# Router-row gathers of the expert stage: completion semaphores and the number of gathers in flight

A Trainium2 kernel in raw Bass, reviewed for correctness before it was run.

## The reference

~~~python
import numpy as np
import jax
import jax.numpy as jnp
def _softmax(x, axis=-1):
    return jax.nn.softmax(x, axis=axis)
def _gelu(x):
    return jax.nn.gelu(x, approximate=True)
def _silu(x):
    return jax.nn.silu(x)
def _sigmoid(x):
    return jax.nn.sigmoid(x)
def _layernorm(x, axis=-1, eps=1e-05):
    m = jnp.mean(x, axis=axis, keepdims=True)
    v = jnp.var(x, axis=axis, keepdims=True)
    return (x - m) / jnp.sqrt(v + eps)
def _scatter_add(tgt, idx, src, axis=0):
    return tgt.at[idx].add(src)
def _segment_sum(src, seg, n):
    return jax.ops.segment_sum(src, seg, n)
kernel_name = 'mk_gps_d1_gnn_r8_88f187'
def setup_inputs(seed: int=0):
    np.random.seed(seed)
    _w = jnp.asarray
    def _rec_inputs():
        import jax
        import jax.numpy as jnp
        _gk = jax.random.key(seed)
        x = -0.0006008 + 1.001 * jax.random.normal(jax.random.fold_in(_gk, 1), (12500, 256), jnp.float32)
        _s = jax.random.randint(jax.random.fold_in(_gk, 2), (100000,), 0, 12500, jnp.int32)
        _d = jax.random.randint(jax.random.fold_in(_gk, 3), (100000,), 0, 12500, jnp.int32)
        _loop = jnp.arange(12500, dtype=jnp.int32)
        src = jnp.concatenate([_s, _d, _loop])
        dst = jnp.concatenate([_d, _s, _loop])
        _o = jnp.argsort(dst, stable=True)
        src = src[_o]
        dst = dst[_o]
        return (x, src, dst)
    x, src, dst = _rec_inputs()
    def _L0_gnn_setup():
        import jax, jax.numpy as jnp
        import numpy as np
        N_NODES = 1250
        N_EDGES = 40000
        D_IN = 256
        D_OUT = 256
        key = jax.random.key(seed)
        k1, k2, k3, k4 = jax.random.split(key, 4)
        x = jax.random.normal(k1, (N_NODES, D_IN), dtype=jnp.float32)
        edge_index = jax.random.randint(k2, (2, N_EDGES), 0, N_NODES, dtype=jnp.int64)
        weight = jax.random.normal(k3, (2 * D_IN, D_OUT), dtype=jnp.float32) / np.sqrt(2 * D_IN)
        bias = jax.random.normal(k4, (D_OUT,), dtype=jnp.float32)
        return {'x': x, 'edge_index': edge_index, 'weight': weight, 'bias': bias}
    _L0_gnn_all = _L0_gnn_setup()
    _L0_gnn_in = {k: v for k, v in _L0_gnn_all.items() if k in ('weight', 'bias')}
    del _L0_gnn_all
    def _L0_mix_setup():
        import jax, jax.numpy as jnp
        import numpy as np
        HEADS = 8
        DIM_HEAD = 64
        EPS = 1e-05
        def _inst_norm_lastdim(t):
            mu = jnp.mean(t, axis=-1, keepdims=True)
            var = jnp.mean(jnp.square(t - mu), axis=-1, keepdims=True)
            return (t - mu) * jax.lax.rsqrt(var + EPS)
        key = jax.random.key(seed)
        k1, k2, k3, k4 = jax.random.split(key, 4)
        b, n, dim = (4, 1024, 256)
        inner = HEADS * DIM_HEAD
        x = jax.random.normal(k1, (b, n, dim), dtype=jnp.float32)
        Wqkv = jax.random.normal(k2, (3 * inner, dim), dtype=jnp.float32) * (1.0 / np.sqrt(dim))
        Wout = jax.random.normal(k3, (dim, inner), dtype=jnp.float32) * (1.0 / np.sqrt(inner))
        bout = jax.random.normal(k4, (dim,), dtype=jnp.float32) * 0.01
        return {'x': x, 'Wqkv': Wqkv, 'Wout': Wout, 'bout': bout}
    _L0_mix_all = _L0_mix_setup()
    _L0_mix_in = {k: v for k, v in _L0_mix_all.items() if k in ('Wqkv', 'Wout', 'bout')}
    del _L0_mix_all
    def _L0_ffn_setup():
        import jax, jax.numpy as jnp
        import numpy as np
        B, N, D = (16, 512, 256)
        NUM_EXPERTS, TOP_K, HEADS = (4, 2, 4)
        N_EDGES = 131072
        LN_EPS = 1e-05
        def _layernorm(x, g, b):
            mu = x.mean(-1, keepdims=True)
            var = ((x - mu) ** 2).mean(-1, keepdims=True)
            return (x - mu) * jax.lax.rsqrt(var + LN_EPS) * g + b
        def _forward(x, edge_index, W_gat, att_src, att_dst, b_gat, ln_gamma, ln_beta, W1, b1, W2, b2):
            Bc, Nc, Dc = x.shape
            M = Bc * Nc
            x_flat = x.reshape(M, Dc)
            h = (x_flat @ W_gat).reshape(M, HEADS, NUM_EXPERTS)
            loops = jnp.arange(M, dtype=edge_index.dtype)
            src = jnp.concatenate([edge_index[0], loops])
            dst = jnp.concatenate([edge_index[1], loops])
            a_src = (h * att_src).sum(-1)
            a_dst = (h * att_dst).sum(-1)
            e = jax.nn.leaky_relu(a_src[src] + a_dst[dst], negative_slope=0.2)
            e_max = jax.ops.segment_max(e, dst, num_segments=M)
            ee = jnp.exp(e - e_max[dst])
            denom = jax.ops.segment_sum(ee, dst, num_segments=M)
            alpha = ee / (denom[dst] + 1e-16)
            msg = h[src] * alpha[:, :, None]
            agg = jax.ops.segment_sum(msg, dst, num_segments=M).reshape(M, HEADS * NUM_EXPERTS) + b_gat
            scores = _layernorm(agg, ln_gamma, ln_beta).reshape(M, HEADS, NUM_EXPERTS).mean(1)
            scores = scores.reshape(Bc, Nc, NUM_EXPERTS)
            topk_s, topk_i = jax.lax.top_k(scores, TOP_K)
            w = jax.nn.softmax(topk_s, axis=-1)
            out = jnp.zeros_like(x)
            for ei in range(NUM_EXPERTS):
                g = jnp.where(topk_i == ei, w, 0.0).sum(-1)
                hh = jax.nn.gelu(x @ W1[ei] + b1[ei], approximate=False)
                out = out + g[..., None] * (hh @ W2[ei] + b2[ei])
            return out
        key = jax.random.key(seed)
        ks = jax.random.split(key, 8)
        s = 0.05
        return {'x': jax.random.normal(ks[0], (B, N, D), jnp.float32), 'W_gat': jax.random.normal(ks[1], (D, HEADS * NUM_EXPERTS), jnp.float32) * s, 'att_src': jax.random.normal(ks[2], (HEADS, NUM_EXPERTS), jnp.float32) * s, 'att_dst': jax.random.normal(ks[3], (HEADS, NUM_EXPERTS), jnp.float32) * s, 'b_gat': jnp.zeros((HEADS * NUM_EXPERTS,), jnp.float32), 'ln_gamma': jnp.ones((HEADS * NUM_EXPERTS,), jnp.float32), 'ln_beta': jnp.zeros((HEADS * NUM_EXPERTS,), jnp.float32), 'W1': jax.random.normal(ks[4], (NUM_EXPERTS, D, 2 * D), jnp.float32) * s, 'b1': jnp.zeros((NUM_EXPERTS, 2 * D), jnp.float32), 'W2': jax.random.normal(ks[5], (NUM_EXPERTS, 2 * D, D), jnp.float32) * s, 'b2': jnp.zeros((NUM_EXPERTS, D), jnp.float32), 'edge_index': jax.random.randint(ks[6], (2, N_EDGES), 0, B * N, jnp.int32)}
    _L0_ffn_all = _L0_ffn_setup()
    _L0_ffn_in = {k: v for k, v in _L0_ffn_all.items() if k in ('W_gat', 'att_src', 'att_dst', 'b_gat', 'ln_gamma', 'ln_beta', 'W1', 'b1', 'W2', 'b2', 'edge_index')}
    del _L0_ffn_all
    return {'x': x, 'src': src, 'dst': dst, 'L0_gnn_weight': _L0_gnn_in['weight'], 'L0_gnn_bias': _L0_gnn_in['bias'], 'L0_mix_Wqkv': _L0_mix_in['Wqkv'], 'L0_mix_Wout': _L0_mix_in['Wout'], 'L0_mix_bout': _L0_mix_in['bout'], 'L0_ffn_W_gat': _L0_ffn_in['W_gat'], 'L0_ffn_att_src': _L0_ffn_in['att_src'], 'L0_ffn_att_dst': _L0_ffn_in['att_dst'], 'L0_ffn_b_gat': _L0_ffn_in['b_gat'], 'L0_ffn_ln_gamma': _L0_ffn_in['ln_gamma'], 'L0_ffn_ln_beta': _L0_ffn_in['ln_beta'], 'L0_ffn_W1': _L0_ffn_in['W1'], 'L0_ffn_b1': _L0_ffn_in['b1'], 'L0_ffn_W2': _L0_ffn_in['W2'], 'L0_ffn_b2': _L0_ffn_in['b2'], 'L0_ffn_edge_index': _L0_ffn_in['edge_index']}
def reference(x, src, dst, L0_gnn_weight, L0_gnn_bias, L0_mix_Wqkv, L0_mix_Wout, L0_mix_bout, L0_ffn_W_gat, L0_ffn_att_src, L0_ffn_att_dst, L0_ffn_b_gat, L0_ffn_ln_gamma, L0_ffn_ln_beta, L0_ffn_W1, L0_ffn_b1, L0_ffn_W2, L0_ffn_b2, L0_ffn_edge_index):
    import jax
    import jax.numpy as jnp
    def _L0_gnn_ref(x, edge_index, weight, bias):
        import jax, jax.numpy as jnp
        import numpy as np
        N_NODES = 1250
        N_EDGES = 40000
        D_IN = 256
        D_OUT = 256
        n = x.shape[0]
        src, dst = (edge_index[0], edge_index[1])
        summed = jax.ops.segment_sum(x[src], dst, num_segments=n)
        deg = jax.ops.segment_sum(jnp.ones_like(src, dtype=x.dtype), dst, num_segments=n)
        agg = summed / jnp.maximum(deg, 1.0)[:, None]
        out = jnp.concatenate([x, agg], axis=-1) @ weight
        out = out / jnp.linalg.norm(out, axis=-1, keepdims=True)
        return out + bias
    def _L0_mix_ref(x, Wqkv, Wout, bout):
        import jax, jax.numpy as jnp
        import numpy as np
        HEADS = 8
        DIM_HEAD = 64
        EPS = 1e-05
        def _inst_norm_lastdim(t):
            mu = jnp.mean(t, axis=-1, keepdims=True)
            var = jnp.mean(jnp.square(t - mu), axis=-1, keepdims=True)
            return (t - mu) * jax.lax.rsqrt(var + EPS)
        b, n, dim = x.shape
        qkv = jnp.einsum('bnc,fc->bnf', x, Wqkv)
        q, k, v = jnp.split(qkv, 3, axis=-1)
        def to_heads(t):
            return t.reshape(b, n, HEADS, DIM_HEAD).transpose(0, 2, 1, 3)
        q, k, v = (to_heads(q), to_heads(k), to_heads(v))
        k = _inst_norm_lastdim(k)
        v = _inst_norm_lastdim(v)
        dots = jnp.einsum('bhnd,bhne->bhde', k, v)
        out = jnp.einsum('bhnd,bhde->bhne', q, dots) / n
        out = out.transpose(0, 2, 1, 3).reshape(b, n, HEADS * DIM_HEAD)
        return jnp.einsum('bnf,cf->bnc', out, Wout) + bout
    def _L0_ffn_ref(x, W_gat, att_src, att_dst, b_gat, ln_gamma, ln_beta, W1, b1, W2, b2, edge_index):
        import jax, jax.numpy as jnp
        import numpy as np
        B, N, D = (16, 512, 256)
        NUM_EXPERTS, TOP_K, HEADS = (4, 2, 4)
        N_EDGES = 131072
        LN_EPS = 1e-05
        def _layernorm(x, g, b):
            mu = x.mean(-1, keepdims=True)
            var = ((x - mu) ** 2).mean(-1, keepdims=True)
            return (x - mu) * jax.lax.rsqrt(var + LN_EPS) * g + b
        def _forward(x, edge_index, W_gat, att_src, att_dst, b_gat, ln_gamma, ln_beta, W1, b1, W2, b2):
            Bc, Nc, Dc = x.shape
            M = Bc * Nc
            x_flat = x.reshape(M, Dc)
            h = (x_flat @ W_gat).reshape(M, HEADS, NUM_EXPERTS)
            loops = jnp.arange(M, dtype=edge_index.dtype)
            src = jnp.concatenate([edge_index[0], loops])
            dst = jnp.concatenate([edge_index[1], loops])
            a_src = (h * att_src).sum(-1)
            a_dst = (h * att_dst).sum(-1)
            e = jax.nn.leaky_relu(a_src[src] + a_dst[dst], negative_slope=0.2)
            e_max = jax.ops.segment_max(e, dst, num_segments=M)
            ee = jnp.exp(e - e_max[dst])
            denom = jax.ops.segment_sum(ee, dst, num_segments=M)
            alpha = ee / (denom[dst] + 1e-16)
            msg = h[src] * alpha[:, :, None]
            agg = jax.ops.segment_sum(msg, dst, num_segments=M).reshape(M, HEADS * NUM_EXPERTS) + b_gat
            scores = _layernorm(agg, ln_gamma, ln_beta).reshape(M, HEADS, NUM_EXPERTS).mean(1)
            scores = scores.reshape(Bc, Nc, NUM_EXPERTS)
            topk_s, topk_i = jax.lax.top_k(scores, TOP_K)
            w = jax.nn.softmax(topk_s, axis=-1)
            out = jnp.zeros_like(x)
            for ei in range(NUM_EXPERTS):
                g = jnp.where(topk_i == ei, w, 0.0).sum(-1)
                hh = jax.nn.gelu(x @ W1[ei] + b1[ei], approximate=False)
                out = out + g[..., None] * (hh @ W2[ei] + b2[ei])
            return out
        return _forward(x, edge_index, W_gat, att_src, att_dst, b_gat, ln_gamma, ln_beta, W1, b1, W2, b2)
    edge_index = jnp.stack([src, dst])
    xn = _layernorm(x, axis=-1)
    x = x + _L0_gnn_ref(xn, edge_index, L0_gnn_weight, L0_gnn_bias) + _L0_mix_ref(xn[None], L0_mix_Wqkv, L0_mix_Wout, L0_mix_bout)[0]
    x = x + _L0_ffn_ref(_layernorm(x, axis=-1)[None], L0_ffn_W_gat, L0_ffn_att_src, L0_ffn_att_dst, L0_ffn_b_gat, L0_ffn_ln_gamma, L0_ffn_ln_beta, L0_ffn_W1, L0_ffn_b1, L0_ffn_W2, L0_ffn_b2, L0_ffn_edge_index)[0]
    return x
_drawn_inputs = setup_inputs
def setup_inputs(seed=0):
    import zlib
    import numpy as np
    out = dict(_drawn_inputs(seed))
    spreads = {'L0_ffn_b_gat': (0.0, 0.1),
     'L0_ffn_ln_gamma': (1.0, 0.2),
     'L0_ffn_ln_beta': (0.0, 0.1),
     'L0_ffn_b1': (0.0, 0.1),
     'L0_ffn_b2': (0.0, 0.1)}
    factors = {'L0_mix_bout': 2.777, 'L0_ffn_att_src': 2.732, 'L0_ffn_att_dst': 5.257}
    for name, (base, spread) in spreads.items():
        noise = np.random.default_rng([zlib.crc32(name.encode()), seed]).standard_normal(out[name].shape)
        drawn = base * np.exp(spread * noise) if base else spread * noise
        out[name] = jnp.asarray(drawn.astype(out[name].dtype))
    for name, factor in factors.items():
        out[name] = (out[name] * factor).astype(out[name].dtype)
    return out
~~~

## The kernel before

This version passed the check below.

Parts that the change does not touch are left out, as marked.

~~~python
import concourse.bass as bass
from concourse import mybir
from contextlib import ExitStack
f32 = mybir.dt.float32
i32 = mybir.dt.int32
bf16 = mybir.dt.bfloat16
ALU = mybir.AluOpType
ACT = mybir.ActivationFunctionType
AX = mybir.AxisListType
N, D = 12500, 256
NP = 125
NT = N // NP
NG = NT // 4
P = 128
EG = 212500
EF = 131072
GC = 1664
GJ = GC // P
FC = EF // P
HEADS, DH = 8, 64
INNER = HEADS * DH
NE = 4
RH = 4
ROW = 28
REC = 24
FAR = 16000.0
NEG = -1.0e30
MAGIC = 12582912.0
EPS = 1e-5
GU = 16
HU = GU // 2
SPANS = GC // GU
QUAD = 4
ID_BITS = 14
ID_MASK = (1 << ID_BITS) - 1
KEY_ONE = 1 << 30
AD_ROWS = EF + N + (P - NP) * NT
RES_ROWS = EF + 1 + P
LEVELS = 17
LANE_LEVELS = 10
W = 64
NB = FC // W
NBUF = 3
YR = 8
AR = 4
FT = 20
FG = NT // FT
NS = 2 * SPANS
MIX_AT = NT + 3
HISTS = FC // 8
POST_AT = 2 * SPANS + 4 - NT
SPANS_AT = SPANS - NT // 2
PLACES_AT = HISTS + 4
LN_TILES = -(-N // P)
LB = 14
LN_FIRST, LN_STEP = 28, 12
LN_BATCHES = LN_TILES // LB
LN_LEFT = N - (LN_TILES - 1) * P
def walk(eng, last, stages):
    on = lambda s: tuple(begin <= s - lag < end for lag, begin, end, _ in stages)
    def half(s, i):
        for works, (lag, _, _, emit) in zip(on(s), stages):
            if works:
                k = s - lag
                emit(k + i * 4, k // 2 + i * 2, k % 2, k // 2 % 2)
    s = 0
    while s < last:
        n = s
        while n + 4 <= last and all(on(n + u) == on(s) for u in range(4)):
            n += 4
        if n - s >= 8:
            with eng.Fori(0, (n - s) // 4) as i:
                for u in range(4):
                    half(s + u, i)
            s = n
        else:
            for u in range(4):
                half(s + u, 0)
            s += 4
def wait_after(eng, sem, value):
    if not (isinstance(value, int) and value <= 0):
        eng.wait_ge(sem, value)
def repeat(eng, count, body):
    with eng.If(count > 0):
        with eng.Fori(0, count) as i:
            body(i)
def to_all(row):
    return row.broadcast_to([P, row.shape[1]])
def along(a, n):
    return a.rearrange("p (m o) -> p m o", o=1).broadcast_to([a.shape[0], a.shape[1], n])
def row_of(a, n):
    return a.rearrange("(o f) -> o f", o=1).broadcast_to([NP, n])
def swaps_before(level):
    if level <= LANE_LEVELS:
        return 0
    home = LANE_LEVELS * (LANE_LEVELS + 1) // 2
    return home + sum(2 + (m - LANE_LEVELS) + LANE_LEVELS for m in range(LANE_LEVELS + 1, level))
def unit_after(b):
    t = int((b + 1) * 5.65) + 3
    return t if t % 4 < 2 else t + 4 - t % 4
def build(nc, x, src, dst, gnn_w, gnn_b, wqkv, wkv_t, wout_t, bout, w_gat, att_src, att_dst,
          b_gat, ln_g, ln_b, w1, b1, w2, b2, fedge, out):
    ctx = ExitStack()
    with ctx:
        sb = lambda name, shape, dt=f32: ctx.enter_context(nc.sbuf_tensor(name, shape, dt))
        pb = lambda name, shape, dt=f32: ctx.enter_context(nc.psum_tensor(name, shape, dt))
        sem = lambda name: ctx.enter_context(nc.semaphore(name))
        dram = lambda name, shape, dt=f32: nc.dram_tensor(name, shape, dt, kind="Internal").ap()
        xn_rows = dram("xn_rows", [N, D])
        sum_rows = dram("sum_rows", [2 * N + P, D + 1])
        x1_rows = dram("x1_rows", [NT, P, D])
        route_rows = dram("route_rows", [N, ROW])
        ad_rows = dram("ad_rows", [AD_ROWS, RH])
        rec_rows = dram("rec_rows", [RES_ROWS, REC])
        y_rows = dram("y_rows", [NT, P, NE * D])
        xn_turned = dram("xn_turned", [NT, P, 2 * NP])
        x2_turned = dram("x2_turned", [NT, P, 2 * NP])
        chunk_lo = dram("chunk_lo", [GC, 1])
        chunk_hi = dram("chunk_hi", [GC, 1])
        wide = sb("wide", [P, P + 1])
        ident, from_left = wide[:, 1:P + 1], wide[:, 0:P]
        above = sb("above", [P, P])
        iota_j = sb("iota_j", [P, P])
        iota_p = sb("iota_p", [P, 1])
        ones = sb("ones", [P, 1])
        neg_first = sb("neg_first", [P, NT])
        zeros_b = sb("zeros_b", [P, 512], bf16)
        eps_c = sb("eps_c", [P, 1])
        arena = sb("arena", [P, 8192])
        hi_e, lo_e, key_a, key_b = (arena[:, k * FC:(k + 1) * FC] for k in range(4))
        wkv = arena[:, 4096:6144].rearrange("p (k f) -> p k f", k=2)
        wq = arena[:, 6144:7168].rearrange("p (k f) -> p k f", k=4)
        wo = arena[:, 7168:8192].rearrange("p (k f) -> p k f", k=4)
        w1_sb = arena[:, 0:4096].rearrange("p (k e f) -> p k e f", k=2, e=NE)
        w2_sb = arena[:, 4096:8192].rearrange("p (e k f) -> p e k f", e=NE, k=4)
        idx = sb("idx", [P, FC], i32)
        keep = sb("keep", [P, FC])
        gap = sb("gap", [P, FC])
        first_i = sb("first_i", [P, 1], i32)
# ... lines 140 to 151 left out
        PS = [pb(f"PS{k}", [P, 512]) for k in range(8)]
        graph = ExitStack()
        gb = lambda name, shape, dt=f32: graph.enter_context(nc.sbuf_tensor(name, shape, dt))
# ... lines 155 to 167 left out
        flat = setup.enter_context(nc.sbuf_tensor("flat", [P, 18176], f32))[:]
# ... lines 169 to 194 left out
        with nc.Block() as block:
            @block.sync
            def _(sp):
                FULL = EG // (P * P) * P * P
# ... lines 199 to 223 left out
            @block.gpsimd
            def _(pool):
                nc.gpsimd.memset(wide[:], 0.0)
                nc.gpsimd.memset(above[:], 1.0)
# ... lines 228 to 232 left out
                nc.gpsimd.memset(end_i[:], EF).then_inc(s_const, 1)
                pool.wait_ge(s_const, 1)
                nc.gpsimd.affine_select(out=wide[:], in_=wide[:], compare_op=ALU.not_equal, fill=1.0, base=1,
                                        pattern=[[-1, P + 1]], channel_multiplier=1)
# ... lines 237 to 329 left out
        with ExitStack() as stage, nc.Block() as block:
            one = lambda name, shape, dt=f32: stage.enter_context(nc.sbuf_tensor(name, shape, dt))
            ev = lambda name: stage.enter_context(nc.semaphore(name))
# ... lines 333 to 342 left out
            AGAIN = PS[2]
# ... lines 344 to 357 left out
            TR = PS[0:2]
# ... lines 359 to 374 left out
            @block.gpsimd
            def _(pool):
                nc.gpsimd.iota(lane_no[:], [[0, 1]], base=0, channel_multiplier=1).then_inc(s_z, 1)
                nc.gpsimd.memset(zero4[:], 0.0).then_inc(s_z, 1)
                nc.gpsimd.memset(x_all[:, LN_TILES - 1, :], 0.0).then_inc(s_z, 1)
                for b in range(LN_BATCHES):
                    pool.wait_ge(s_rs, b + 1)
                    for j in range(b * LB, (b + 1) * LB):
                        nc.gpsimd.tensor_scalar(x_all[:, j, :], x_all[:, j, :], nm[:, j:j + 1], rs[:, j:j + 1],
                                                ALU.add, ALU.mult).then_inc(s_xo, 1)
                def add_again(count):
                    pool.wait_ge(s_xs, (LN_BATCHES + 1) * 16)
                    with pool.Fori(0, count) as c:
                        pool.wait_ge(s_ai, c * 16 + 16)
                        pool.sem_inc(s_gate, 1)
                        pool.indirect_dma_start(out=again_row[:, 0:D], out_offset=None, in_=xn_rows,
                                                in_offset=bass.IndirectOffsetOnAxis(ap=again_i[:, 0:1], axis=0)).then_inc(s_ar, 16)
                if_any(pool, chunks_again(pool), add_again)
            @block.sync
            def _(sp):
# ... lines 395 to 565 left out
        with ExitStack() as stage, nc.Block() as block:
            one = lambda name, shape, dt=f32: stage.enter_context(nc.sbuf_tensor(name, shape, dt))
            two = lambda name, shape, dt=f32: [one(f"{name}{u}", shape, dt) for u in range(2)]
            ev = lambda name: stage.enter_context(nc.semaphore(name))
# ... lines 570 to 587 left out
            SUM, XT, CNT, DT, KP, VP = PS[0], PS[1], PS[2], PS[3], PS[4:6], PS[6:8]
            UP, MP = PS[4:6], PS[6]
# ... lines 590 to 688 left out
            @block.gpsimd
            def _(pool):
                nc.gpsimd.iota(spare[:], [[1, NP]], base=EF, channel_multiplier=NP, allow_small_or_imprecise_dtypes=True).then_inc(s_sp, 1)
                for s in range(NS):
                    g, h, w = s // 2, s % 2, s // 2 % 2
                    pool.wait_ge(s_used[h], g + 1)
                    for q in range(HU):
                        pool.indirect_dma_start(out=rows[w][h][:, q, 0:D], out_offset=None, in_=xn_rows,
                                                in_offset=bass.IndirectOffsetOnAxis(ap=gsrc[:, s * HU + q:s * HU + q + 1], axis=0)
                                                ).then_inc(s_rows[w][(h * HU + q) // QUAD], 16)
                for t in range(NT):
                    pool.wait_ge(s_hc, t + 2)
                    pool.indirect_dma_start(out=ad_rows, out_offset=bass.IndirectOffsetOnAxis(ap=start_i[:, t:t + 1], axis=0),
                                            in_=ad_all[:, t, :], in_offset=None).then_inc(s_ads, 16)
            @block.vector
            def _(dve):
# ... lines 705 to 798 left out
                def residual(j, _, u, w):
# ... lines 800 to 802 left out
                    G, MX = GM[u][0:NP, 0:D], GM[u][0:NP, D:2 * D]
# ... lines 804 to 877 left out
            def _(pe):
# ... lines 879 to 916 left out
                    pe.wait_ge(s_vn, j + 3)
                    for q in range(4):
                        last = mm(DT[:, q * P:(q + 1) * P], v_sb[u][:, q * P:(q + 1) * P], k_sb[u][:, q * P:(q + 1) * P],
                                  start=False, stop=False)
                    last.then_inc(s_dt, 1)
                def count_nodes(i, _, u, w):
                    for h in range(2):
                        pe.wait_ge(s_oh, i * 2 + (h + 1))
                        for q in range(4 * h, 4 * h + 4):
                            last = mm(CNT[0:NT, 0:NP], oh_hi[:, q, :], oh_lo[:, q, :], start=False, stop=False)
                        last.then_inc(s_ohm, 1)
                def mixed(_, t, u, w):
                    zero(DT[:, :], P, 512, start=False, stop=True).then_inc(s_mixp, 1)
                    pe.wait_ge(s_mixd, 1)
                    for q in range(4):
                        last = mm(UP[q // 2][:, (q % 2) * D:(q % 2 + 1) * D], dt_sb[:, q, :], wo[:, q, :], start=True, stop=True)
                        if q % 2:
                            last.then_inc(s_mixp, 1)
                    pe.wait_ge(s_mixd, 3)
                    for k in range(2):
                        for q in range(4):
                            last = mm(MP[:, k * D:(k + 1) * D], wq[:, q, k * P:(k + 1) * P], u_sb[:, q, :], start=q == 0, stop=q == 3)
                    last.then_inc(s_mixp, 1)
                    pe.wait_ge(s_mixd, 4)
                def places(_, t, u, w):
                    zero(CNT[0:NT, 0:NP], NT, NP, start=False, stop=True).then_inc(s_plp, 1)
                    pe.wait_ge(s_pld, 1)
                    mm(CNT[0:NT, 511:512], above[0:NT, 0:NT], upto[:, NP - 1:NP], start=True, stop=True).then_inc(s_plp, 1)
                    pe.wait_ge(s_pld, 2)
                    nc.tensor.transpose(CNT[0:NP, P:P + NT], from_s[:], ident[0:NT, 0:NT])
                    nc.tensor.transpose(CNT[0:NP, P + NT:P + 2 * NT], last_s[:], ident[0:NT, 0:NT]).then_inc(s_plp, 1)
                def turn_mean(j, _, u, w):
                    pe.wait_ge(s_mean, j + 1)
                    pe.wait_ge(s_stc, j + 1)
                    for k in range(2):
                        last = nc.tensor.transpose(ST[:, k * NP:(k + 1) * NP], m_in[u][:, k * P:(k + 1) * P], ident[0:NP, 0:NP])
                    last.then_inc(s_st, 1)
                def linear(j, _, u, w):
                    G, MX = GM[u][0:NP, 0:D], GM[u][0:NP, D:2 * D]
                    pe.wait_ge(s_stc, j + 2)
                    pe.wait_ge(s_pl[u], (j - u) * 16 + 32)
                    wait_after(pe, s_x1, j)
                    for k in range(2):
                        xk = p_t[u][:, k * NP:(k + 1) * NP]
                        mm(G, xk, wg[:, k, :], start=k == 0, stop=False)
                        mm(G, s_t[u][:, k * NP:(k + 1) * NP], wg[:, 2 + k, :], start=False, stop=k == 1)
                    for k in range(2):
                        last = mm(MX, p_t[u][:, k * NP:(k + 1) * NP], mix[:, k, :], start=k == 0, stop=k == 1)
                    last.then_inc(s_lin, 1)
                def turn_x2(j, _, u, w):
                    pe.wait_ge(s_x2, j + 3)
                    pe.wait_ge(s_x2c, j + 1)
                    for k in range(2):
                        last = nc.tensor.transpose(X2[:, k * NP:(k + 1) * NP], x2[u][:, k * P:(k + 1) * P], ident[0:NP, 0:NP])
                    last.then_inc(s_x2p, 1)
                def router(j, _, u, w):
                    pe.wait_ge(s_x2c, j + 2)
                    pe.wait_ge(s_hc, j + 1)
                    for k in range(2):
                        last = mm(H[0:NP, 0:24], x2_t[u][:, k * NP:(k + 1) * NP], wr[:, k, :], start=k == 0, stop=k == 1)
                    last.then_inc(s_h, 1)
                walk(pe, POST_AT + NT + 7, [
                    (2, 0, NT, keys_values), (1, 0, NT, turn), (3, 0, NT, outer), (POST_AT + 2, 0, NT, linear),
                    (POST_AT + 1, 0, NT, turn_mean), (POST_AT + 4, 0, NT, turn_x2), (POST_AT + 5, 0, NT, router), (0, 0, HISTS, count_nodes),
                    (MIX_AT, 0, 1, mixed), (PLACES_AT, 0, 1, places), (0, 0, NS, sums)])
        graph.close()
        with ExitStack() as stage, nc.Block() as block:
            one = lambda name, shape, dt=f32: stage.enter_context(nc.sbuf_tensor(name, shape, dt))
            two = lambda name, shape, dt=f32: [one(f"{name}{u}", shape, dt) for u in range(2)]
            ev = lambda name: stage.enter_context(nc.semaphore(name))
            b1_sb, b2_b = one("b1_sb", [P, 16]), one("b2_b", [NP, NE * D])
            bg, lg, lb = one("bg", [NP, 16]), one("lg", [NP, 16]), one("lb", [NP, 16])
            first_e = one("first_e", [NP, 4, 4])
            x2g = two("x2g", [P, 2, 4, NP])
            hid = one("hid", [P, 16, 4 * NP])
            y_sb = two("y_sb", [P, NE * D])
            nb = [one(f"nb{q}", [P, W, ROW]) for q in range(NBUF)]
            ad = one("ad", [P, FC, RH])
            ad_first = one("ad_first", [P, ROW])
            m_run = two("m_run", [P, RH, W + 1])
            z3, dd = one("z3", [P, 3, RH, W]), one("dd", [P, 2, RH, W])
            msg = one("msg", [P, W, 20])
            rec = two("rec", [P, W, REC])
            ends, endt = one("ends", [P, 4, 20]), one("endt", [20, 4, P])
            fm, fx = one("fm", [20, P + 1]), one("fx", [20, P + 1])
            zc, dc = one("zc", [20, 3, P]), one("dc", [20, 2, P])
            back = one("back", [P, 2, 20])
            fix_i, put_i, fix = one("fix_i", [P, 1], i32), one("put_i", [P, 1], i32), one("fix", [P, REC])
            z4, d4 = one("z4", [P, 3, RH]), one("d4", [P, 2, RH])
            own, res = two("own", [NP, FT, ROW]), two("res", [P, FT, REC])
            zf, df = one("zf", [NP, 3, FT, RH]), one("df", [NP, 2, FT, RH])
            q5, q6 = one("q5", [NP, FT, 20]), one("q6", [NP, FT, 20])
            rden, agg, asq = one("rden", [NP, FT, 4]), one("agg", [NP, FT, 16]), one("asq", [NP, FT, 16])
            m4, v4 = one("m4", [NP, FT]), one("v4", [NP, FT])
            sc, sx, gt, eq = one("sc", [NP, FT, 4]), one("sx", [NP, FT, 4]), one("gt", [NP, FT, 4, 4]), one("eq", [NP, FT, 4, 4])
            rank = one("rank", [NP, FT, 4])
            gate = one("gate", [NP, NT, 4])
            y_in = [arena[:, q * NE * D:(q + 1) * NE * D] for q in range(YR)]
            x1_in = [hid[:].rearrange("p c n -> p (c n)")[:, q * D:(q + 1) * D] for q in range(YR)]
            acc = [one(f"acc{q}", [NP, D]) for q in range(AR)]
            HP, Y = PS[0:4], (PS[4:6], PS[6:8])
            s_pl = ev("s_pl")
            s_fe = ev("s_fe")
            s_adl = ev("s_adl")
            s_adf = ev("s_adf")
            s_nb = [ev(f"s_nb{q}") for q in range(NBUF)]
            s_nbf = ev("s_nbf")
            s_dif = ev("s_dif")
            s_ex = ev("s_ex")
            s_rec = ev("s_rec")
            s_recs = [ev(f"s_recs{u}") for u in range(2)]
            s_ends = ev("s_ends")
            s_endt = ev("s_endt")
            s_endc = ev("s_endc")
            s_endd = ev("s_endd")
            s_ende = ev("s_ende")
            s_fx = ev("s_fx")
            s_back = ev("s_back")
            s_fix = ev("s_fix")
            s_fixl = ev("s_fixl")
            s_fixd = ev("s_fixd")
            s_fixe = ev("s_fixe")
            s_fixed = ev("s_fixed")
            s_fixs = ev("s_fixs")
            s_own = ev("s_own")
            s_res = [ev(f"s_res{u}") for u in range(2)]
            s_mrg = ev("s_mrg")
            s_resd = ev("s_resd")
            s_rese = ev("s_rese")
            s_var = ev("s_varf")
            s_rt = ev("s_rtf")
            s_sx = ev("s_sx")
            s_sxe = ev("s_sxe")
            s_x2l = [ev(f"s_x2l{u}") for u in range(2)]
            s_hp = ev("s_hp")
            s_hid = ev("s_hid")
            s_y = ev("s_y")
            s_yc = ev("s_yc")
            s_ys = [ev(f"s_ys{u}") for u in range(2)]
            s_yl = [ev(f"s_yl{q}") for q in range(YR)]
            s_acc = ev("s_acc")
            s_out = [ev(f"s_out{q}") for q in range(AR)]
            batches_after = lambda t: [b for b in range(NB) if unit_after(b) == t]
            LAST = unit_after(NB - 1)
            assert LAST + 4 < NT and LAST // 4 == NG - 2
            @block.sync
            def _(sp):
                for to, of in ((b1_sb[:], b1), (b2_b[:], row_of(b2.rearrange("e f -> (e f)"), NE * D)), (bg[:], row_of(b_gat, 16)),
                               (lg[:], row_of(ln_g, 16)), (lb[:], row_of(ln_b, 16))):
                    sp.dma_start(to, of).then_inc(s_pl, 16)
                def load_group(g):
                    u = g % 2
                    if g >= 2:
                        sp.wait_ge(s_hp, (g - 1) * 16)
                    for i in range(4):
                        sp.dma_start(x2g[u][:, :, i, :], x2_turned[4 * g + i].rearrange("p (k n) -> p k n", k=2)).then_inc(s_x2l[u], 16)
                load_group(0)
                load_group(1)
                sp.wait_ge(s_ads, 16 * NT)
                sp.dma_start(ad[:], ad_rows[0:EF, :].rearrange("(p f) h -> p f h", p=P)).then_inc(s_adl, 16)
                for t in range(NT):
                    sp.wait_ge(s_yc, t + 1)
                    sp.dma_start(y_rows[t], y_sb[t % 2][:]).then_inc(s_ys[t % 2], 16)
                    for b in batches_after(t - 2):
                        sp.wait_ge(s_rec, b + 1)
                        sp.dma_start(rec_rows[0:EF, :].rearrange("(p f) c -> p f c", p=P)[:, b * W:(b + 1) * W, :],
                                     rec[b % 2][:]).then_inc(s_recs[b % 2], 16)
                    if t % 4 == 0 and t // 4 + 2 < NG:
                        load_group(t // 4 + 2)
                def final_loads(t):
                    q = t % YR
                    if t % FT == 0:
                        k = t // FT
                        if k >= 2:
                            sp.wait_ge(s_mrg, k - 1)
                        sp.dma_start(own[k % 2][:], route_rows[t * NP:(t + FT) * NP, :].rearrange("(t p) c -> p t c", p=NP)).then_inc(s_own, 16)
                    if t >= YR:
                        sp.wait_ge(s_acc, t - YR + 1)
                    sp.dma_start(y_in[q], y_rows[t]).then_inc(s_yl[q], 16)
                    sp.dma_start(x1_in[q], x1_rows[t]).then_inc(s_yl[q], 16)
                sp.wait_ge(s_y, NT)
                for u in range(2):
                    sp.wait_ge(s_ys[u], 16 * NT // 2)
                for t in range(YR):
                    final_loads(t)
                for t in range(NT):
                    sp.wait_ge(s_acc, t + 1)
                    sp.dma_start(out[t * NP:(t + 1) * NP, :], acc[t % AR][:]).then_inc(s_out[t % AR], 16)
                    if t + YR < NT:
                        final_loads(t + YR)
                for q in range(AR):
                    sp.wait_ge(s_out[q], 16 * NT // AR)
            @block.gpsimd
            def _(pool):
                nc.gpsimd.memset(first_e[:], 1.0).then_inc(s_fe, 1)
                pool.wait_ge(s_fe, 1)
                nc.gpsimd.affine_select(out=first_e[:], in_=first_e[:], compare_op=ALU.is_gt, fill=0.0, base=0,
                                        pattern=[[1, 4], [-1, 4]], channel_multiplier=0).then_inc(s_fe, 1)
                pool.indirect_dma_start(out=ad_first[:], out_offset=None, in_=route_rows,
                                        in_offset=bass.IndirectOffsetOnAxis(ap=first_i[:, 0:1], axis=0)).then_inc(s_adf, 16)
                for b in range(NB):
                    if b >= NBUF:
                        pool.wait_ge(s_nbf, b - NBUF + 1)
                    for c in range(W):
                        pool.indirect_dma_start(out=nb[b % NBUF][:, c, :], out_offset=None, in_=route_rows,
                                                in_offset=bass.IndirectOffsetOnAxis(ap=idx[:, b * W + c:b * W + c + 1], axis=0)
                                                ).then_inc(s_nb[b % NBUF], 16)
                for u in range(2):
                    pool.wait_ge(s_recs[u], 16 * NB // 2)
                pool.wait_ge(s_fix, 1)
                pool.indirect_dma_start(out=fix[:], out_offset=None, in_=rec_rows,
                                        in_offset=bass.IndirectOffsetOnAxis(ap=fix_i[:, 0:1], axis=0)).then_inc(s_fixl, 16)
                pool.wait_ge(s_fixed, 1)
                pool.indirect_dma_start(out=rec_rows, out_offset=bass.IndirectOffsetOnAxis(ap=put_i[:, 0:1], axis=0),
                                        in_=fix[:], in_offset=None).then_inc(s_fixs, 16)
                pool.wait_ge(s_fixs, 16)
                for t in range(NT):
                    k = t // FT
                    if t % FT == 0 and k >= 2:
                        pool.wait_ge(s_mrg, k - 1)
                    pool.indirect_dma_start(out=res[k % 2][:, t % FT, :], out_offset=None, in_=rec_rows,
                                            in_offset=bass.IndirectOffsetOnAxis(ap=end_i[:, t:t + 1], axis=0)).then_inc(s_res[k % 2], 16)
            @block.vector
            def _(dve):
                v = nc.vector
                by_head = lambda a: a.rearrange("p c (h e) -> p c h e", e=5)
                def leaky(a):
                    v.scalar_tensor_tensor(out=a, in0=a, scalar=0.2, in1=a, op0=ALU.mult, op1=ALU.max)
                def start_ad():
                    dve.wait_ge(s_adl, 16)
                    dve.wait_ge(s_adf, 16)
                    v.tensor_copy(ad[:, 0:1, :], ad_first[:, 24:28].rearrange("p (o h) -> p o h", o=1))
                    v.drain()
                    for h in range(RH):
                        v.tensor_tensor_scan(out=ad[:, :, h], data0=keep[:], data1=ad[:, :, h], initial=0.0, op0=ALU.mult, op1=ALU.add)
                    for u in range(2):
                        v.memset(m_run[u][:, :, 0:1], NEG)
                    v.drain()
                def scores(b):
                    at_b = slice(b * W, (b + 1) * W)
                    mr, of = m_run[b % 2], nb[b % NBUF]
                    dve.wait_ge(s_nb[b % NBUF], (b // NBUF + 1) * 16 * W)
                    if b:
                        v.tensor_copy(mr[:, :, 0:1], m_run[(b + 1) % 2][:, :, W:W + 1])
                        v.drain()
                    for h in range(RH):
                        v.tensor_tensor_scan(out=mr[:, h, 1:W + 1], data0=gap[:, at_b], data1=of[:, :, 20 + h],
                                             initial=mr[:, h, 0:1], op0=ALU.add, op1=ALU.max)
                    ad_b = ad[:, at_b, :].rearrange("p c h -> p h c")
                    v.tensor_tensor(z3[:, 0, :, :], of[:, :, 20:24].rearrange("p c h -> p h c"), ad_b, ALU.add)
                    v.drain()
                    v.tensor_tensor(z3[:, 1, :, :], mr[:, :, 0:W], ad_b, ALU.add)
                    v.tensor_tensor(z3[:, 2, :, :], mr[:, :, 1:W + 1], ad_b, ALU.add)
                    v.drain()
                    leaky(z3[:])
                    v.drain()
                    for k in range(2):
                        v.tensor_tensor(dd[:, k, :, :], z3[:, k, :, :], z3[:, 2, :, :], ALU.subtract)
                    v.drain()
                    v.tensor_scalar(dd[:], dd[:], 0.0, None, ALU.min).then_inc(s_dif, 1)
                def records(b):
                    at_b = slice(b * W, (b + 1) * W)
                    mr, of, to = m_run[b % 2], nb[b % NBUF], rec[b % 2]
                    if b >= 2:
                        dve.wait_ge(s_recs[b % 2], (b // 2) * 16)
                    v.tensor_copy(to[:, :, 20:24].rearrange("p c h -> p h c"), mr[:, :, 1:W + 1])
                    dve.wait_ge(s_ex, b + 1)
                    v.tensor_tensor(dd[:, 1, :, :], dd[:, 1, :, :],
                                    keep[:, at_b].rearrange("p (o c) -> p o c", o=1).broadcast_to([P, RH, W]), ALU.mult)
                    for h in range(RH):
                        last = v.tensor_tensor(msg[:, :, 5 * h:5 * h + 5], of[:, :, 5 * h:5 * h + 5], along(dd[:, 0, h, :], 5), ALU.mult)
                    last.then_inc(s_nbf, 1)
                    v.drain()
                    for k in range(20):
                        last = v.tensor_tensor_scan(out=to[:, :, k], data0=dd[:, 1, k // 5, :], data1=msg[:, :, k],
                                                    initial=rec[(b + 1) % 2][:, W - 1, k:k + 1] if b else 0.0, op0=ALU.mult, op1=ALU.add)
                    last.then_inc(s_rec, 1)
                h5 = lambda a: a.rearrange("p (h o) -> p h o", o=1).broadcast_to([P, RH, 5])
                def lane_ends():
                    at_end = rec[(NB - 1) % 2][:, W - 1:W, :]
                    e5 = lambda k: ends[:, k, :].rearrange("p (h e) -> p h e", e=5)
                    v.drain()
                    v.tensor_copy(e5(0), h5(rec[(NB - 1) % 2][:, W - 1, 20:24]))
                    v.tensor_copy(e5(1), h5(ad[:, FC - 1, :]))
                    v.tensor_copy(ends[:, 2:3, :], at_end[:, :, 0:20])
                    v.tensor_copy(ends[:, 3, :], lane[:, 4:5].broadcast_to([P, 20])).then_inc(s_ends, 1)
                    v.tensor_scalar(lane[:, 5:6], lane[:, 5:6], 1.0, None, ALU.subtract)
                    v.tensor_scalar(lane[:, 6:7], iota_p[:], float(EF + 1), None, ALU.add)
                    v.tensor_scalar(lane[:, 7:8], lane[:, 3:4], 1.0, -NEG, ALU.subtract, ALU.mult)
                    v.memset(fm[:, 0:1], NEG)
                    v.memset(fx[:, 0:1], 0.0)
                    v.drain()
                    v.tensor_copy(fix_i[:], lane[:, 5:6]).then_inc(s_fix, 1)
                    v.tensor_tensor(lane[:, 5:6], lane[:, 5:6], lane[:, 6:7], ALU.subtract)
                    v.drain()
                    v.scalar_tensor_tensor(out=lane[:, 5:6], in0=lane[:, 5:6], scalar=lane[:, 3:4], in1=lane[:, 6:7], op0=ALU.mult, op1=ALU.add)
                    v.drain()
                    v.tensor_copy(put_i[:], lane[:, 5:6])
                def over_lanes():
                    dve.wait_ge(s_endt, 1)
                    v.tensor_copy(endt[:], HP[0][0:20, :].rearrange("p (k n) -> p k n", k=4)).then_inc(s_endc, 1)
                    v.drain()
                    v.tensor_scalar(dc[:, 0, :], endt[:, 3, :], 1.0, -NEG, ALU.subtract, ALU.mult)
                    v.drain()
                    v.tensor_tensor_scan(out=fm[:, 1:P + 1], data0=dc[:, 0, :], data1=endt[:, 0, :], initial=NEG, op0=ALU.add, op1=ALU.max)
                    v.tensor_tensor(zc[:, 0, :], endt[:, 0, :], endt[:, 1, :], ALU.add)
                    v.drain()
                    v.tensor_tensor(zc[:, 1, :], fm[:, 0:P], endt[:, 1, :], ALU.add)
                    v.tensor_tensor(zc[:, 2, :], fm[:, 1:P + 1], endt[:, 1, :], ALU.add)
                    v.drain()
                    leaky(zc[:])
                    v.drain()
                    for k in range(2):
                        v.tensor_tensor(dc[:, k, :], zc[:, k, :], zc[:, 2, :], ALU.subtract)
                    v.drain()
                    v.tensor_scalar(dc[:], dc[:], 0.0, None, ALU.min).then_inc(s_endd, 1)
                def lane_sums():
                    dve.wait_ge(s_ende, 1)
                    v.tensor_tensor(dc[:, 0, :], dc[:, 0, :], endt[:, 2, :], ALU.mult)
                    v.tensor_tensor(dc[:, 1, :], dc[:, 1, :], endt[:, 3, :], ALU.mult)
                    v.drain()
                    v.tensor_tensor_scan(out=fx[:, 1:P + 1], data0=dc[:, 1, :], data1=dc[:, 0, :], initial=0.0, op0=ALU.mult, op1=ALU.add).then_inc(s_fx, 1)
                def first_maxima():
                    dve.wait_ge(s_back, 1)
                    v.tensor_copy(back[:], HP[1][:, 0:40].rearrange("p (k c) -> p k c", k=2))
                    v.drain()
                    cm = back[:, 0, :].rearrange("p (h e) -> p h e", e=5)[:, :, 0:1].rearrange("p h e -> p (h e)")
                    v.tensor_scalar(z4[:, 1, :], cm, lane[:, 3:4], lane[:, 7:8], ALU.mult, ALU.add)
                    dve.wait_ge(s_fixl, 16)
                    v.tensor_copy(z4[:, 0, :], fix[:, 20:24])
                    v.drain()
                    v.tensor_tensor(z4[:, 2, :], z4[:, 0, :], z4[:, 1, :], ALU.max)
                    v.drain()
                    v.tensor_copy(fix[:, 20:24], z4[:, 2, :])
                    v.drain()
                    v.tensor_tensor(z4[:], z4[:], ad_first[:, 24:28].rearrange("p (o h) -> p o h", o=1).broadcast_to([P, 3, RH]), ALU.add)
                    v.drain()
                    leaky(z4[:])
                    v.drain()
                    v.tensor_tensor(d4[:], z4[:, 0:2, :], z4[:, 2:3, :].broadcast_to([P, 2, RH]), ALU.subtract).then_inc(s_fixd, 1)
                def first_records():
                    dve.wait_ge(s_fixe, 1)
                    f5 = fix[:, 0:20].rearrange("p (h e) -> p h e", e=5)
                    c5 = back[:, 1, :].rearrange("p (h e) -> p h e", e=5)
                    v.tensor_tensor(f5, f5, h5(d4[:, 0, :]), ALU.mult)
                    v.tensor_tensor(c5, c5, h5(d4[:, 1, :]), ALU.mult)
                    v.drain()
# ... lines 1264 to 1440 left out
_INS = ["x", "src", "dst", "L0_gnn_weight", "L0_gnn_bias", "L0_mix_Wqkv", "kv_turned", "out_turned", "L0_mix_bout",
        "L0_ffn_W_gat", "L0_ffn_att_src", "L0_ffn_att_dst", "L0_ffn_b_gat", "L0_ffn_ln_gamma", "L0_ffn_ln_beta",
        "L0_ffn_W1", "b1_cols", "L0_ffn_W2", "L0_ffn_b2", "L0_ffn_edge_index"]
def kernel(**inputs):
# ... lines 1445 to 1453 left out
    for name in _INS:
        a = np.ascontiguousarray(given[name])
        arrays[f"in_{name}"] = a
        args.append(nc.dram_tensor(f"in_{name}", a.shape, mybir.dt.from_np(a.dtype), kind="ExternalInput").ap())
    args.append(nc.dram_tensor("out", (N, D), f32, kind="ExternalOutput").ap())
# ... lines 1459 to 1462 left out
~~~

## The change

The last stage gathers one router row per edge slot with 1024 indirect DMAs from the Pool queue, 64 per batch into three rotating buffers. The change keeps at most `AHEAD = 4` of these gathers in flight by giving each residue of the column index its own semaphore and making Pool wait for the preceding gather on that semaphore before it issues the next. The Vector engine then waits on all four semaphores for the running total of its batch, instead of on one semaphore per buffer.

~~~diff
--- before.py
+++ after.py
@@ -30,8 +30,9 @@
 GU = 16
 HU = GU // 2
 SPANS = GC // GU
 QUAD = 4
+AHEAD = 4
 ID_BITS = 14
 ID_MASK = (1 << ID_BITS) - 1
 KEY_ONE = 1 << 30
 AD_ROWS = EF + N + (P - NP) * NT
@@ -1018,9 +1019,9 @@
             s_pl = ev("s_pl")
             s_fe = ev("s_fe")
             s_adl = ev("s_adl")
             s_adf = ev("s_adf")
-            s_nb = [ev(f"s_nb{q}") for q in range(NBUF)]
+            s_nb = [ev(f"s_nb{q}") for q in range(AHEAD)]
             s_nbf = ev("s_nbf")
             s_dif = ev("s_dif")
             s_ex = ev("s_ex")
             s_rec = ev("s_rec")
@@ -1117,11 +1118,13 @@
                 for b in range(NB):
                     if b >= NBUF:
                         pool.wait_ge(s_nbf, b - NBUF + 1)
                     for c in range(W):
+                        if b or c >= AHEAD:
+                            pool.wait_ge(s_nb[c % AHEAD], (b * W + c) // AHEAD * 16)
                         pool.indirect_dma_start(out=nb[b % NBUF][:, c, :], out_offset=None, in_=route_rows,
                                                 in_offset=bass.IndirectOffsetOnAxis(ap=idx[:, b * W + c:b * W + c + 1], axis=0)
-                                                ).then_inc(s_nb[b % NBUF], 16)
+                                                ).then_inc(s_nb[c % AHEAD], 16)
                 for u in range(2):
                     pool.wait_ge(s_recs[u], 16 * NB // 2)
                 pool.wait_ge(s_fix, 1)
                 pool.indirect_dma_start(out=fix[:], out_offset=None, in_=rec_rows,
@@ -1154,9 +1157,10 @@
                     v.drain()
                 def scores(b):
                     at_b = slice(b * W, (b + 1) * W)
                     mr, of = m_run[b % 2], nb[b % NBUF]
-                    dve.wait_ge(s_nb[b % NBUF], (b // NBUF + 1) * 16 * W)
+                    for q in range(AHEAD):
+                        dve.wait_ge(s_nb[q], (b + 1) * 16 * W // AHEAD)
                     if b:
                         v.tensor_copy(mr[:, :, 0:1], m_run[(b + 1) % 2][:, :, W:W + 1])
                         v.drain()
                     for h in range(RH):
~~~

## The check

The check is the build for the chip, then a run in the instruction-level simulator with its race detector on. The run must end, and the outputs must be finite and agree with the reference within bounds. The ways it can end:

A. it passes
B. a data race: two accesses to the same memory (SBUF, PSUM or DRAM) that nothing orders, a PSUM bank conflict among them
C. a semaphore race: a wait that different increments can meet, or an increment or clear that is not ordered with a wait and can change what the wait sees
D. deadlock or hang: instructions wait on each other for ever, whether the build finds the cycle, the simulator stops, or the run times out
E. NaN or inf turns up in an output or on the way
F. wrong values: finite, but they differ from the reference by more than the check allows
G. a read of memory that was never written or still holds another tile's data, or an access out of bounds
H. the build refuses the kernel: no space, an operand or instruction that the hardware rules do not allow, or a check of the builder such as low-precision accumulation
I. the chip stops the program with an error

## The review, before the run

**Sizes.** `FC = EF // P = 1024`, `W = 64`, `NB = 16`, `NBUF = 3`, `AHEAD = 4`. Since 64 is a multiple of 4, `c % AHEAD` equals the global gather number `k = b*W + c` modulo 4, so the residue does not shift between batches.

**Pool's wait against its increments.** Gather `k` waits for `s_nb[c % AHEAD]` to reach `(b * W + c) // AHEAD * 16`. Exactly `k // 4` earlier gathers use that semaphore, each adding 16.
- For `b=0, c=4` the wait is 16, met by gather 0 alone.
- For `b=1, c=0` it is 256, met by the 16 gathers of batch 0 with residue 0.
- For `b=15, c=63` it is `1023//4*16 = 4080`, met by the preceding 255 gathers.

The four gathers that skip the wait under `if b or c >= AHEAD` are the first on their semaphores. No wait asks for an increment issued later in Pool's own stream.

**Vector's wait.** `(b + 1) * 16 * W // AHEAD` is `256 * (b + 1)`. Each batch adds 16 gathers times 16, or 256, to each semaphore. The last value is 4096 and all 4096 are issued. All four residues are waited on, so all 64 columns of `nb[b % NBUF]` have landed before the scans read `of`.

**Shared semaphore (least trusted place).** Batches now share the four semaphores, and batch `b+1` may increment them while Vector still waits for batch `b`. The Trainium skill's page "DMA: Bandwidth & Descriptors" warns that two DMAs in flight on one semaphore can fill each other's counts.

Here that cannot happen. Gather `k+4` is issued only after `s_nb` shows that gather `k` has completed, so each semaphore has at most one DMA outstanding. The value `256*(b+1)` can only come from the first `16*(b+1)` gathers of that residue. Later increments only raise a value already reached. Removing Pool's wait would break Vector's count; with it, the order is total for each semaphore.

**Buffer reuse.** `nb[b % NBUF]` is rewritten only after `pool.wait_ge(s_nbf, b - NBUF + 1)`. `s_nbf` is incremented by the last `msg` product in `records`, after `scores` read columns 20 to 23. Batch 3 therefore waits for `records(0)`. The change leaves this intact, and no new write can overtake a read.

**Deadlock.** Pool's new waits depend only on its own earlier DMAs, whose inputs `route_rows` and `idx` come from earlier stages. Batches 0 to 2 need nothing from Vector. Batch 3 needs `records(0)`, which needs batch 0 and ACT's `s_ex`. Pool's later work (`s_recs`, `s_fix`) follows all gathers in both versions. No cycle is added.

**Semaphore supply.** The visible list of this stage comes to 58 with the extra one, and the stage's semaphores are released through `stage`. The Trainium skill's overview gives 256 per core, so the extra one should fit beside those held by the outer context.

**Other users of `s_nb`.** In the shown code only Pool's loop and `scores` name it. A user in the omitted tail would still expect the old totals. However, `nb` is read in `scores` and `records`, both on Vector, and ACT's visible handshake is `s_dif` to `s_ex`. Such a user is unlikely.

**End of stage.** Vector's wait for `b = 15` covers every increment, so none is left outstanding.

**Unchanged.** Gather addresses, tile shapes, dtypes and arithmetic are the same. No new memory is read, so NaN, bounds and numerics stay as in the passing version. Throttling to four gathers costs time at most.

Chances: A 92%, B 1%, C 3%, D 2%, E 0.2%, F 0.6%, G 0.3%, H 0.7%, I 0.2%.

Forecast: A

## The result

The version passed the check. It also gave the right result on a Trainium2 chip.

## An earlier try

An earlier version of this change failed with a semaphore race:

~~~text
SemaphoreRace: Pool (I-13563) waits for semaphore $199 s_nb0 >= 16, which can be met by Pool (I-13551) (incremented it to 16) and also by Pool (I-13560) (incremented it to 64): on hardware the wait may pass after either.
~~~

From that version to this one:

~~~diff
--- before.py
+++ after.py
@@ -1014,19 +1014,19 @@
             gate = one("gate", [NP, NT, 4])
             y_in = [arena[:, q * NE * D:(q + 1) * NE * D] for q in range(YR)]
             x1_in = [hid[:].rearrange("p c n -> p (c n)")[:, q * D:(q + 1) * D] for q in range(YR)]
             acc = [one(f"acc{q}", [NP, D]) for q in range(AR)]
             HP, Y = PS[0:4], (PS[4:6], PS[6:8])
             s_pl = ev("s_pl")
             s_fe = ev("s_fe")
             s_adl = ev("s_adl")
             s_adf = ev("s_adf")
-            s_nb = [ev(f"s_nb{q}") for q in range(NBUF)]
+            s_nb = [ev(f"s_nb{q}") for q in range(AHEAD)]
             s_nbf = ev("s_nbf")
             s_dif = ev("s_dif")
             s_ex = ev("s_ex")
             s_rec = ev("s_rec")
             s_recs = [ev(f"s_recs{u}") for u in range(2)]
             s_ends = ev("s_ends")
             s_endt = ev("s_endt")
             s_endc = ev("s_endc")
             s_endd = ev("s_endd")
@@ -1113,24 +1113,23 @@
                 pool.wait_ge(s_fe, 1)
                 nc.gpsimd.affine_select(out=first_e[:], in_=first_e[:], compare_op=ALU.is_gt, fill=0.0, base=0,
                                         pattern=[[1, 4], [-1, 4]], channel_multiplier=0).then_inc(s_fe, 1)
                 pool.indirect_dma_start(out=ad_first[:], out_offset=None, in_=route_rows,
                                         in_offset=bass.IndirectOffsetOnAxis(ap=first_i[:, 0:1], axis=0)).then_inc(s_adf, 16)
                 for b in range(NB):
                     if b >= NBUF:
                         pool.wait_ge(s_nbf, b - NBUF + 1)
                     for c in range(W):
-                        at = b * W + c - AHEAD
-                        if at >= 0:
-                            pool.wait_ge(s_nb[at // W % NBUF], (at // W // NBUF * W + at % W + 1) * 16)
+                        if b or c >= AHEAD:
+                            pool.wait_ge(s_nb[c % AHEAD], (b * W + c) // AHEAD * 16)
                         pool.indirect_dma_start(out=nb[b % NBUF][:, c, :], out_offset=None, in_=route_rows,
                                                 in_offset=bass.IndirectOffsetOnAxis(ap=idx[:, b * W + c:b * W + c + 1], axis=0)
-                                                ).then_inc(s_nb[b % NBUF], 16)
+                                                ).then_inc(s_nb[c % AHEAD], 16)
                 for u in range(2):
                     pool.wait_ge(s_recs[u], 16 * NB // 2)
                 pool.wait_ge(s_fix, 1)
                 pool.indirect_dma_start(out=fix[:], out_offset=None, in_=rec_rows,
                                         in_offset=bass.IndirectOffsetOnAxis(ap=fix_i[:, 0:1], axis=0)).then_inc(s_fixl, 16)
                 pool.wait_ge(s_fixed, 1)
                 pool.indirect_dma_start(out=rec_rows, out_offset=bass.IndirectOffsetOnAxis(ap=put_i[:, 0:1], axis=0),
                                         in_=fix[:], in_offset=None).then_inc(s_fixs, 16)
                 pool.wait_ge(s_fixs, 16)
@@ -1153,19 +1152,20 @@
                     v.drain()
                     for h in range(RH):
                         v.tensor_tensor_scan(out=ad[:, :, h], data0=keep[:], data1=ad[:, :, h], initial=0.0, op0=ALU.mult, op1=ALU.add)
                     for u in range(2):
                         v.memset(m_run[u][:, :, 0:1], NEG)
                     v.drain()
                 def scores(b):
                     at_b = slice(b * W, (b + 1) * W)
                     mr, of = m_run[b % 2], nb[b % NBUF]
-                    dve.wait_ge(s_nb[b % NBUF], (b // NBUF + 1) * 16 * W)
+                    for q in range(AHEAD):
+                        dve.wait_ge(s_nb[q], (b + 1) * 16 * W // AHEAD)
                     if b:
                         v.tensor_copy(mr[:, :, 0:1], m_run[(b + 1) % 2][:, :, W:W + 1])
                         v.drain()
                     for h in range(RH):
                         v.tensor_tensor_scan(out=mr[:, h, 1:W + 1], data0=gap[:, at_b], data1=of[:, :, 20 + h],
                                              initial=mr[:, h, 0:1], op0=ALU.add, op1=ALU.max)
                     ad_b = ad[:, at_b, :].rearrange("p c h -> p h c")
                     v.tensor_tensor(z3[:, 0, :, :], of[:, :, 20:24].rearrange("p c h -> p h c"), ad_b, ALU.add)
                     v.drain()
~~~

## Which parts matter

Each of these was run through the same check:

- the change without its part at lines 1121 to 1123 (from `pool.indirect_dma_start(out=nb[b % NBUF][:, c, :], out_offset=None, in`) of the kernel before: failed with a semaphore race ("SemaphoreRace: DVE (I-17002) waits for semaphore $199 s_nb0 >= 256, which can be met by Pool (I-13551) (incremented it to 16), Pool (I-13554) (incremented it to 32), Pool (I-13557) (incremented it to 48), Pool (I-13560) (incremented it to 64), Pool (I-13563) (incremented it to 80), Pool (I-13566) (incremented it to 96), Pool (I-13569) (incremented it to 112), Pool (I-13572) (incremented it to 128), Pool (I-13575) (incremented it to 144), Pool (I-13578) (incremented it to 160), Pool (I-13581) (incremented it to 176), Pool (I-13584) (incremented it to 192)")
- the change without its part at lines 1158 to 1158 (from `dve.wait_ge(s_nb[b % NBUF], (b // NBUF + 1) * 16 * W)`) of the kernel before: deadlocked ("DeadlockException: Deadlock detected! / simulate(): machine quiescent with 46 timeline(s) still parked — deadlock: /   core 0 I-12721: parked on SemWait { wait: SyncWait { sync_type: semaphore, id: 237, ant_name: Some("s_yc"), wait_mode: sem_ge_imm, wait_value: Some(10), wait_reg: None }, receive_overhead_ns: 0 }")

## Why

The risk is in reading a running total on a semaphore that several DMAs raise. The waits hold because a semaphore never has two gathers in flight.

**Pool's wait.** Number the gathers `k = b*W + c`. Gather `k` increments `s_nb[c % AHEAD]`. Before it is issued, Pool waits for `(b * W + c) // AHEAD * 16`, which is everything issued on that semaphore so far. At `b=0, c=4` that is 16, and only gather 0 has used `s_nb[0]`. No subset of increments can meet the wait early.

**The earlier try** kept one semaphore per buffer and waited for part of a total. At `b=0, c=4` its `at` is 0, so it waited for `s_nb[0]` at 16 while gathers 0 to 3 all raised `s_nb[0]`, to 64 in all. The tool names that wait, `s_nb0 >= 16`, with an increment to 16 and one to 64. Four gathers in flight on one counter cannot say which has finished. Both tries allow about the same number in flight; the difference is which semaphore each gather raises.

**Vector's wait.** `(b + 1) * 16 * W // AHEAD` is 256 per batch on each of four semaphores. Pool may already be in batch `b+1` or `b+2`, so this is a partial total. It is safe because increments on one semaphore come in a fixed order: the value 256 is gather 60's on `s_nb[0]`, and gather 64 waits for that value before it is issued.

**Left out at lines 1121 to 1123.** This restores `s_nb[b % NBUF]` as the target and also removes Pool's wait. The message agrees: `s_nb0` rises by 16 every three instruction numbers, 16 to 192, with I-13551 at 16 and I-13560 at 64 as in the earlier try's message, where gathers 0 to 3 all raise it, so neighbouring gathers share it. All 64 gathers of batch 0 then raise `s_nb0`, to 1024, and Vector's 256 is a partial total of them. `s_nb[3]` would get no increment, but the race came first. Removing Pool's wait alone, with the four targets kept, was not run; by the count it leaves Vector the same unordered partial total once batches overlap.

**Left out at line 1158.** Vector waits for `s_nb[0] >= 1024` in `scores(0)`. In Pool's code, batches 0 to 2 come first and give `s_nb[0]` 3 × 256 = 768. Then batch 3 opens with `pool.wait_ge(s_nbf, b - NBUF + 1)`, a wait for 1. Vector's calls are among the lines left out, but `records(0)` uses the `dd` that `scores(0)` writes, so the wait in `scores(0)` comes before `records(0)`, where `last.then_inc(s_nbf, 1)` stands. Vector waits for gathers that Pool has not issued, and Pool waits for the increment behind Vector's wait. The printed line shows only one of the 46 parked timelines, a wait for `s_yc` at 10, and neither of these two waits. The cycle is counted from the code, not named by the tool.

**The old form was sound too.** The kernel before put 64 gathers on one semaphore and passed. Its wait was for everything issued on that semaphore, because batch `b+3` was held behind `s_nbf`.

**Buffers.** `nb[b % NBUF]` is still rewritten only after `s_nbf`, raised by the last `msg` product. The four gathers in flight write different columns.

**Semaphore supply.** The messages put `s_nb0` at $199 and `s_yc` at 237. Counting the printed list with four `s_nb` gives exactly 237 for `s_yc` and 252 for the last `s_out`. The extra semaphore fits, as the pass shows.

The evidence does not settle whether limiting the gathers to four was needed at all, nor what it costs in time.

## On a chip

The version also gave the right result on a Trainium2 chip, so little is left open beyond other timings and speed, which nothing shown measures. The Trainium skill's page "DMA: Bandwidth & Descriptors" says that only the full 16 means a DMA's data has landed and that two DMAs in flight on one semaphore can fill each other's count; one gather in flight for each semaphore meets that rule by the code itself.

## The review in hindsight

The forecast was right. The deciding step was "each semaphore has at most one DMA outstanding", drawn from Pool's wait and the matching residues. The earlier try's race shows what happens when that is not so: several gathers in flight on `s_nb0` and a wait for 16.

The remark "Removing Pool's wait would break Vector's count" points the same way as the run without lines 1121 to 1123. That run also put the increments back on `s_nb[b % NBUF]`, so it does not test the wait alone.

One place was closed loosely. The semaphore supply was settled with "should fit beside those held by the outer context", with no number for the outer context, whose lines are partly left out. The later messages give ids from which the last one comes to 252. The review also did not say why the old form, with 64 gathers on one semaphore, was sound.

## What to carry to other kernels

When DMAs are throttled by a count, ask of each wait whether its value is everything that can have been issued on that semaphore by then or only a part. A waiter that needs particular DMAs to have landed can trust a partial total only if no other DMA can raise that semaphore before those have finished; here that came from one semaphore per slot in flight and Pool's wait for that semaphore's full count before the slot was used again. When increments are spread over other semaphores, change every waiter's total in the same edit and recount it against the gates on buffer reuse: an old total of 1024 against 768 reachable increments was a deadlock.
